# A change to a kernel

A Trainium2 kernel in Tile for eight cores. Each change is traced through the code before it is run; then its result is given, and at the end why.

## The inputs

From the reference program:

~~~python
kernel_name = 'mk_adaln_d1_jaxref_r8_e1b811'
~~~

The reference program's inputs, by name, type and shape, before any split over the cores:

~~~text
L0_attn_embeddings: bfloat16 [16, 256, 128]
L0_attn_guidance_trajectories: bfloat16 [64, 128]
L0_ffn_wqkv: bfloat16 [2, 128, 1536]
L0_ffn_q_scale: bfloat16 [2, 64]
L0_ffn_k_scale: bfloat16 [2, 64]
L0_ffn_wo: bfloat16 [2, 512, 128]
L0_ffn_ln_g: bfloat16 [2, 128]
L0_ffn_ln_b: bfloat16 [2, 128]
L0_ffn_w1: bfloat16 [2, 128, 682]
L0_ffn_b1: bfloat16 [2, 682]
L0_ffn_w2: bfloat16 [2, 341, 128]
L0_ffn_b2: bfloat16 [2, 128]
L0_c: bfloat16 [16, 128]
L0_wmod: bfloat16 [128, 768]
~~~

## The kernel

This version passes the check below. Parts that the changes do not touch are left out, as marked.

~~~python
import numpy as np
import ml_dtypes
import concourse.bass as bass
import concourse.tile as tile
from concourse import mybir
FP = mybir.dt.float32
BF = mybir.dt.bfloat16
HF = mybir.dt.float16
ACT = mybir.ActivationFunctionType
ALU = mybir.AluOpType
AX = mybir.AxisListType
B = 2
S = 256
D = 128
H = 8
HID = 341
CH = [(0, 114), (114, 114), (228, 113)]
NEG = -1.0e30
MESH = ("core_a", "core_b", "hbm")
def input_shard_spec():
    return {
        "L0_attn_embeddings": (MESH, None, None),
        "L0_c": (MESH, None),
    }
def _consts():
    cols = {}
    parts = []
    off = 0
    def add(name, a):
        nonlocal off
        a = np.asarray(a, np.float32)
        full = np.zeros((128, a.shape[1]), np.float32)
        full[: a.shape[0]] = a
        cols[name] = (off, a.shape[1])
        parts.append(full)
        off += a.shape[1]
# ... lines 37 to 56 left out
    early = off
    add("blk", r[:, None] // 32 == r[None, :] // 32)
    for q in range(4):
        s_ = np.zeros((128, 128))
        s_[r % 32 == q] = 1
        add("selm%d" % q, s_)
    def ok(i, j):
        return (i >= j) & (i <= j + 64)
# ... lines 65 to 79 left out
    for nm, f in (("tq", np.sqrt(8.0) * sc), ("tk", np.sqrt(8.0) / sc)):
        add(nm, np.tile(np.concatenate([-s_ * f, c * f, s_ * f], 1), (4, 1)))
    add("cen", np.eye(128) - 1.0 / 128)
    add("avg", np.full((128, 128), 1.0 / 128))
    return np.concatenate(parts, 1).astype(np.float16), masks, cols, early, e0
class PB:
    def __init__(self, name, dt=FP):
        self.name, self.dt, self.t, self.left = name, dt, None, 0
LAT = {"PE": 0.2, "DVE": 0.13, "ACT": 0.14, "POOL": 0.16}
class Plan:
    def __init__(self):
        self.ops = []
        self.need = []
        self.avail = {}
    def __call__(self, eng, cost, fn, r=(), w=(), need=0):
        self.ops.append((eng, cost, fn, list(r), list(w)))
        self.need.append(need)
    def solve(self, nbank=8):
        ops = self.ops
        n = len(ops)
        preds = [dict() for _ in range(n)]
        writers, readers = {}, {}
        banks = [[] for _ in range(n)]
        uses = {}
        base = [0.0] * n
        def dep(i, j):
            if i != j:
                a, b = ops[j][0], ops[i][0]
                lat = 0.0 if a == b == "PE" else LAT[a]
                if a != "PE" and b == "PE":
                    lat -= 0.08
                preds[i][j] = max(lat, 0.0)
        for i, (eng, cost, fn, r, w) in enumerate(ops):
            for k in r:
                if k in self.avail:
                    base[i] = max(base[i], self.avail[k])
                for j in writers.get(k, ()):
                    dep(i, j)
                readers.setdefault(k, []).append(i)
            for k in w:
                if isinstance(k, PB):
                    if k not in writers:
                        banks[i].append(k)
                    for j in writers.get(k, ()):
                        dep(i, j)
                rd = readers.pop(k, [])
                for j in rd:
                    dep(i, j)
                if [j for j in rd if j != i]:
                    writers[k] = []
                writers.setdefault(k, []).append(i)
            for k in set(x for x in r + w if isinstance(x, PB)):
                uses[k] = uses.get(k, 0) + 1
        succ = [[] for _ in range(n)]
        for i in range(n):
            for j, l in preds[i].items():
                succ[j].append((i, l))
        prio = [0.0] * n
        for i in range(n - 1, -1, -1):
            prio[i] = ops[i][1] + max([l + prio[k] for k, l in succ[i]], default=0.0)
        left = dict(uses)
        free = [0.0] * nbank
        efree = {"PE": 0.0, "DVE": 0.0, "ACT": 0.0, "POOL": 0.0}
        npred = [len(p) for p in preds]
        rt = list(base)
        ready = {e: [i for i in range(n) if npred[i] == 0 and ops[i][0] == e] for e in efree}
        out = []
        fin = [0.0] * n
        while len(out) < n:
            best = None
            for e, lst in ready.items():
                cand = []
                for i in lst:
                    st = max(rt[i], efree[e])
                    nb = len(banks[i])
                    if nb:
                        nb = max(nb, self.need[i])
                        if len(free) < nb:
                            continue
                        st = max(st, sorted(free)[nb - 1])
                    cand.append((st, i))
                if not cand:
                    continue
                m = min(cand)[0]
                st, i = min(((st, i) for st, i in cand if st <= m + 0.02), key=lambda x: -prio[x[1]])
                if best is None or (st, -prio[i]) < (best[0], -prio[best[1]]):
                    best = (st, i)
            assert best is not None, "no bank order"
            st, i = best
            eng, cost, fn, r, w = ops[i]
            ready[eng].remove(i)
            free.sort()
            del free[: len(banks[i])]
            f = st + cost
            efree[eng] = f
            fin[i] = f
            out.append((st, i))
            for k in set(x for x in r + w if isinstance(x, PB)):
                left[k] -= 1
                if left[k] == 0:
                    free.append(f + 0.15)
            for k, l in succ[i]:
                rt[k] = max(rt[k], f + l)
                npred[k] -= 1
                if npred[k] == 0:
                    ready[ops[k][0]].append(k)
        self.makespan = max(fin)
        self.order = [i for st, i in sorted(out)]
        self.start = dict((i, st) for st, i in out)
        return self.order
def P_(cols):
    return cols / 1200.0
def V_(cols, rate=1.04, ptr=0):
    return 0.065 + cols * rate / 1000.0 + 0.06 * ptr
def A_(cols, psum=True, ptr=0):
    return (0.05 if psum else 0.093) + cols * 0.000833 + 0.093 * ptr
def kernel(tc: tile.TileContext, ins: dict, outs: list) -> None:
    nc = tc.nc
    pe, dve, act, pool = nc.tensor, nc.vector, nc.scalar, nc.gpsimd
    blob, masks, cols, early, e0 = _consts()
    table = nc.inline_tensor(blob, name="const_blob")
# ... lines 201 to 207 left out
    ):
        def SB(name, shape, dt):
            return wp.tile(list(shape), dt, name=name)
# ... lines 211 to 214 left out
        G = SB("G", [64, D], BF)
# ... lines 216 to 224 left out
        def C(name):
            o, n = cols[name]
            return cst[:, o : o + n]
        nrow = 64 + 64 + 128 + 128 + 128 + 682
        rows = SB("rows", [1, 2, nrow], BF)
        o = 0
        ro = {}
        for nm, n in (("q_scale", 64), ("k_scale", 64), ("ln_g", 128), ("ln_b", 128), ("b2", 128), ("b1", 682)):
# ... lines 233 to 235 left out
        wqkv, wqk, wo, w1, w2 = [], [], [], [], []
# ... lines 237 to 260 left out
        def const(name, v, dt=FP, shape=(128, 1)):
            t = SB(name, shape, dt)
            dve.memset(t[:], v)
            return t
        onescol = const("onescol", 1.0, BF)
        ones = const("ones", 1.0, HF, (128, 128))
        eps = const("eps", 1e-5)
        tiny = const("tiny", 6e-20)
        ln256 = const("ln256", float(np.log(256.0)))
        one = const("one", 1.0, BF, (1, 1))
        xT = SB("xT", [128, 2, S], FP)
# ... lines 272 to 281 left out
        O = Plan()
        O.avail = {
            "x": 2.4, "c": 2.8, "wmod": 4.0, "cst0": 4.3, "G": 4.5, "cst1": 4.8, "rows": 8.5, "wqkv0": 6.0, "cst2": 8.2,
            "identb": 8.4, "msk": 8.9, "wo0": 9.6, "w10": 10.0, "w20": 10.6, "wqkv1": 12.0, "wo1": 12.5, "w11": 13.0, "w21": 13.5,
        }
        cpool = [0]
        def T(nm, shape=(128, 2), dt=FP):
            cpool[0] += 1
            return SB("%s_%d" % (nm, cpool[0]), shape, dt)
        def mm(out, l_, r_, start=True, stop=True, **kw):
            pe.matmul(out, l_, r_, start=start, stop=stop, **kw)
        th, den, om = T("th"), T("den"), T("om")
        scs = [T("sc", dt=BF) for _ in range(3)]
        O("ACT", A_(2, False), lambda: act.activation(th[:], cT[:], ACT.Exp, scale=-1.0), ["c"], ["th"])
        O("DVE", V_(2), lambda: dve.tensor_scalar(den[:], th[:], 1.0, None, ALU.add), ["th"], ["den"])
        O("DVE", V_(16), lambda: dve.reciprocal(den[:], den[:]), ["den"], ["den2"])
        O("DVE", V_(2), lambda: dve.tensor_mul(om[:], den[:], cT[:]), ["den2"], ["om0"])
        for q in range(3):
            O("DVE", V_(2), lambda q=q: dve.tensor_copy(scs[q][:], om[:]), ["om%d" % q], ["sc%d" % q])
            if q < 2:
                O("DVE", V_(2), lambda q=q: dve.tensor_sub(om[:], om[:], scs[q][:]), ["sc%d" % q], ["om%d" % (q + 1)])
        p_c = PB("p_c")
        for q in range(3):
            def f(q=q):
                for s in range(6):
                    mm(p_c.t[:, 2 * s : 2 * s + 2], wmod[:, s, :], scs[q][:], q == 0 and s == 0, q == 2, skip_group_check=True)
# ... lines 308 to 310 left out
        O("DVE", V_(12), lambda: dve.tensor_scalar(mod1[:], pcv(), 1.0, None, ALU.add), [p_c], ["mod1"])
        O("DVE", V_(12), lambda: dve.tensor_copy(modT[:], pcv()), [p_c], ["modT"])
        sgn, cgT, ca06 = T("sgn", (128, 2, 2)), T("cgT", (128, 2, 2)), T("ca06")
        O("DVE", V_(4), lambda: dve.tensor_scalar(sgn[:], modT[:, 2:6:3, :], 0.0, None, ALU.is_ge), ["modT"], ["sg0"])
        O("DVE", V_(4), lambda: dve.tensor_scalar(sgn[:], sgn[:], 2.0, -1.0, ALU.mult, ALU.add), ["sg0"], ["sg1"])
        O("DVE", V_(4), lambda: dve.tensor_mul(cgT[:], sgn[:], modT[:, 2:6:3, :]), ["sg1"], ["cg0"])
        O(
            "DVE", V_(4), lambda: dve.scalar_tensor_tensor(cgT[:], cgT[:], 0.25, sgn[:], ALU.max, ALU.mult), ["cg0"], ["cgT"],
        )
        O("DVE", V_(2), lambda: dve.tensor_scalar(ca06[:], mod1[:, 1, :], 0.6, None, ALU.mult), ["mod1"], ["ca06"])
        cg = T("cg", (128, 2, 2, D), HF)
        dgb = T("dgb", (128, 2, D), HF)
        for b in range(2):
# ... lines 324 to 328 left out
                    "DVE", V_(128, 0.26, 1), lambda dg=dg, src=src: dve.tensor_scalar(dg[:], ident, src, None, ALU.mult),
# ... lines 330 to 335 left out
            O(
                "ACT", A_(256), lambda p_m=p_m, b=b: act.copy(
                    cg[:, b, :, :], p_m.t[:, :256].rearrange("p (i d) -> p i d", i=2)
                ), [p_m], [("cg", b)],
# ... lines 340 to 343 left out
        O("DVE", V_(1), lambda: dve.tensor_scalar(gss[:], gss[:], 1e-16, None, ALU.max), ["gss"], ["gss2"])
        O("ACT", A_(1, False), lambda: act.activation(gl[:], gss[:], ACT.Ln), ["gss2"], ["gl"])
        O("ACT", A_(1, False), lambda: act.activation(grs[:], gl[:], ACT.Exp, scale=-0.5), ["gl"], ["grs"])
        O("DVE", V_(128, 0.26, 1), lambda: dve.tensor_scalar(gn[:], G[:], grs[:], None, ALU.mult), ["grs"], ["gn"])
        p_g = PB("p_g", HF)
        O("PE", P_(64), lambda: pe.transpose(p_g.t[:, :64], gn[:], ident[0:64, 0:64]), ["gn", "cst0"], [p_g])
        O("ACT", A_(64), lambda: act.copy(gnT[:], p_g.t[:, :64]), [p_g], ["gnT"])
        O("POOL", 0.5, lambda: pool.tensor_scalar(G4[:, :D], G[:], 0.4, None, ALU.mult), ["G"], ["G4"])
        for l in range(2):
            for j in range(2):
                for g in range(2):
                    O(
                        "POOL", 0.34, lambda l=l, j=j, g=g: pool.tensor_copy(
                            wqk[l][:, j, g, :, :, :], wqkv[l][:, j, 4 * g : 4 * g + 4, :, :].rearrange("k h r e -> k r h e")
                        ), ["wqkv%d" % l], [("wqk", l, j)],
                    )
        p_v = PB("p_v")
        colT = T("colT", (128, 2, 8))
        rep = T("rep", (1, 2, 4, 4, 32), BF)
        b1c = T("b1c", (114, 2, 6))
        for l in range(2):
            for j, nm in ((0, "q_scale"), (2, "k_scale")):
                for hf in range(2):
                    rr = rows[:, l, ro[nm] + 32 * hf : ro[nm] + 32 * hf + 32]
                    O(
                        "POOL", 0.23, lambda l=l, j=j, hf=hf, rr=rr: pool.tensor_copy(
                            rep[:, l, j + hf, :, :], rr[:, None, :].broadcast_to([1, 4, 32])
                        ), ["rows"], ["rep"],
                    )
        def f():
            first = True
            for l in range(2):
                for j in range(4):
                    mm(p_v.t[:, l * 8 + j : l * 8 + j + 1], rep[:, l, j, :, :], one[:], first, True, skip_group_check=True)
                    first = False
                for j, nm in ((4, "ln_g"), (5, "ln_b"), (6, "b2")):
                    mm(
                        p_v.t[:, l * 8 + j : l * 8 + j + 1], rows[:, l, ro[nm] : ro[nm] + 128], one[:], False, True,
                        skip_group_check=True,
                    )
                for hf in range(2):
                    for c, (c0, cn) in enumerate(CH):
                        f0 = ro["b1"] + hf * HID + c0
                        oo = 16 + l * 6 + hf * 3 + c
                        mm(p_v.t[:cn, oo : oo + 1], rows[:, l, f0 : f0 + cn], one[:], False, True, skip_group_check=True)
        O("PE", 1.7, f, ["rep", "rows"], [p_v])
        def f():
            act.copy(colT[:, :, 0:7], p_v.t[:, :16].rearrange("p (l c) -> p l c", l=2)[:, :, 0:7])
            pb = p_v.t[:, 16:28].rearrange("p (l h c) -> p l h c", l=2, h=2)
            bv = b1c.rearrange("p l (h c) -> p l h c", h=2)
            act.copy(bv[:, :, :, 0:2], pb[:114, :, :, 0:2])
            act.copy(bv[:113, :, :, 2:3], pb[:113, :, :, 2:3])
        O("ACT", 0.2, f, [p_v], ["colT"])
        tabs = [T("tab", (128, 2, 2, 512), HF) for l in range(2)]
        for l in range(2):
            for j, nm in ((1, "tk"), (0, "tq")):
                for hf in range(2):
                    src = C(nm)[:, 256:768] if hf == 0 else C(nm)[:, 0:512]
                    O(
                        "DVE", V_(512, 0.26, 1), lambda l=l, j=j, hf=hf, src=src: dve.tensor_scalar(
                            tabs[l][:, j, hf, :], src, colT[:, l, 2 * j + hf : 2 * j + hf + 1], None, ALU.mult
                        ), ["cst2", "colT"], [("tab", l, j, hf)],
                    )
        xn = T("xn", (128, 2, 2, D), HF)
# ... lines 408 to 411 left out
        hn = T("hn", (128, 2, 2, D), HF)
        def layernorm(src, dst, b, tg, keys, bcols):
            st_, mv, t, rs = T("bst", (128, 2, 6)), T("bmv", (128, 2, 2)), T("brl"), T("brs")
            for i in range(2):
                O("DVE", 0.2, lambda i=i: dve.bn_stats(st_[:, i, :], src[:, b, i, :]), keys(i), [(tg, "st", b, i)])
                O("DVE", 0.07, lambda i=i: dve.bn_aggr(mv[:, i, :], st_[:, i, :]), [(tg, "st", b, i)], [(tg, "mv", b)])
            O("ACT", 0.19, lambda: act.activation(t[:], mv[:, :, 1], ACT.Ln, bias=eps[:, 0:1]), [(tg, "mv", b)], [(tg, "l", b)])
            O("ACT", 0.1, lambda: act.activation(rs[:], t[:], ACT.Exp, scale=-0.5), [(tg, "l", b)], [(tg, "rs", b)])
            for i in range(2):
                O(
                    "DVE", bcols, lambda i=i: dve.tensor_scalar(
                        dst[:, b, i, :], src[:, b, i, :], mv[:, i, 0:1], rs[:, i : i + 1], ALU.subtract, ALU.mult
                    ), [(tg, "rs", b), (tg, "mv", b)], [(tg, "n", b, i)],
                )
        def front(b):
            layernorm(x, xn, b, "x", lambda i: ["x"], 0.22)
            xk = [("x", "n", b, 0), ("x", "n", b, 1)]
            p_d, p_dm, p_t = PB("p_d"), PB("p_dm"), PB("p_t")
            d = [C("d0"), C("d1")]
            def f():
                for i in range(2):
                    mm(p_d.t[:, :256], xn[:, b, i, :], d[i], i == 0, i == 1)
            O("PE", P_(512), f, xk + ["cst0"], [p_d])
            sqd, difT = T("sqd", (128, S), BF), T("difT", (128, S), HF)
            m1 = mod1[:, 1, b : b + 1]
            O("ACT", A_(256, True, 1), lambda: act.activation(sqd[:], p_d.t[:, :256], ACT.Square, scale=m1), [p_d, "mod1"], [("sqd", b)])
            O("DVE", V_(256, 1.04, 1), lambda: dve.tensor_scalar(difT[:], p_d.t[:, :256], m1, None, ALU.mult), [p_d, "mod1"], [("difT", b)])
            def f():
                for t in range(2):
                    ts = slice(t * 128, t * 128 + 128)
                    mm(p_dm.t[:, 128 + t : 129 + t], sqd[:, ts], onescol[:])
            O("PE", 0.06, f, [("sqd", b)], [p_dm])
            def f():
                for t in range(2):
                    ts = slice(t * 128, t * 128 + 128)
                    mm(p_dm.t[:, t * 64 : t * 64 + 64], difT[:, ts], gnT[:])
            O("PE", 0.11, f, [("difT", b), "gnT"], [p_dm])
            def f():
                for t in range(2):
                    for i in range(2):
                        mm(p_t.t[:, t * 128 : t * 128 + 128], d[i][:, t * 128 : t * 128 + 128], xn[:, b, i, :], i == 0, i == 1)
# ... lines 453 to 456 left out
            K = lambda *n: [(k, b) for k in n]
            O("DVE", V_(2), lambda: dve.tensor_scalar(msafe[:], mag2(), 1e-18, None, ALU.max), [p_dm], K("msafe"))
            O("DVE", V_(2), lambda: dve.tensor_scalar(val[:], mag2(), 1e-12, None, ALU.is_gt), [p_dm], K("val"))
# ... lines 460 to 464 left out
                "DVE", V_(128), lambda: dve.tensor_reduce(
                    dm[:], p_dm.t[:, :128].rearrange("p (k g) -> p k g", k=2), AX.X, ALU.max, negate=True
                ), [p_dm], K("dm"),
            )
            O("DVE", V_(2), lambda: dve.scalar_tensor_tensor(inv2[:], inv[:], 2.0, val[:], ALU.mult, ALU.mult), K("inv", "val"), K("inv2"))
            O("DVE", V_(2), lambda: dve.tensor_mul(nb[:], dm[:], inv2[:]), K("dm", "inv2"), K("nb"))
# ... lines 471 to 477 left out
            O("DVE", V_(2), lambda: dve.tensor_scalar(t1[:], ex[:], 1.0, None, ALU.add), K("ex"), K("t1"))
            O("DVE", V_(16), lambda: dve.reciprocal(t1[:], t1[:]), K("t1"), K("t2"))
            O("DVE", V_(2), lambda: dve.tensor_scalar(mw[:], t1[:], 2.0, -1.0, ALU.mult, ALU.add), K("t2"), K("mw"))
            O("DVE", V_(2), lambda: dve.scalar_tensor_tensor(alpha[:], mw[:], 0.5, inv2[:], ALU.mult, ALU.mult), K("mw", "inv2"), K("alpha"))
            O("POOL", 0.12, lambda: pool.tensor_copy(z[:, b, :, D : D + 1], mw[:, :, None]), K("mw"), K("z"))
            for t in range(2):
                O(
                    "DVE", V_(128, 1.04, 1), lambda t=t: dve.scalar_tensor_tensor(
                        z[:, b, t, :D], p_t.t[:, t * 128 : t * 128 + 128], alpha[:, t : t + 1], cg[:, b, 0, :], ALU.mult, ALU.mult
                    ), [p_t] + K("alpha", "cg"), K("z"),
# ... lines 488 to 491 left out
                    "DVE", 0.2, lambda t=t: dve.tensor_scalar(
                        eb[:, b, t, :], e[:, b, t, :], esum[:, t : t + 1], mw[:, t : t + 1], ALU.mult, ALU.mult
                    ), K("es", "mw"), K("eb"),
# ... lines 495 to 497 left out
            def f():
                for i in range(2):
                    mm(p_u.t[:64, 0:256], eb[:, b, i, :], w[i], i == 0, i == 1)
            O("PE", P_(512), f, K("eb") + ["cst1"], [p_u])
            U = T("U", (64, 256), HF)
            O("ACT", A_(256), lambda: act.copy(U[:], p_u.t[:64, 0:256]), [p_u], K("U"))
            pv_ = lambda: p_o.t[:, :258].rearrange("p (t d) -> p t d", t=2)
            def f():
                for t in range(2):
                    for i in range(2):
                        mm(pv_()[:, t, :], w[i][:, t * 128 : t * 128 + 128], z[:, b, i, :], t == 0 and i == 0, False, skip_group_check=True)
            O("PE", P_(516), f, K("z") + ["cst1"], [p_o], need=2)
            def f():
                for t in range(2):
                    mm(pv_()[:, t, :], U[:, t * 128 : t * 128 + 128], G4[:], False, True, skip_group_check=True)
            O("PE", P_(258), f, K("U") + ["G4"], [p_o])
            ws, tr = T("ws"), T("tr", (128, 2, D))
            O("DVE", V_(2), lambda: dve.tensor_scalar(ws[:], pv_()[:, :, D], 1e-8, None, ALU.max), [p_o], K("ws"))
# ... lines 516 to 518 left out
                    "DVE", V_(128, 1.04, 1), lambda t=t: dve.scalar_tensor_tensor(
                        tr[:, t, :], pv_()[:, t, :D], ws[:, t : t + 1], cg[:, b, 1, :], ALU.mult, ALU.mult
                    ), [p_o] + K("ws2", "cg"), [("tr", b, t)],
                )
                O("DVE", V_(128), lambda t=t: dve.tensor_add(x1[:, b, t, :], tr[:, t, :], x[:, b, t, :]), [("tr", b, t)], [("x1", b, t)])
# ... lines 524 to 529 left out
            O(
                "DVE", V_(256, 1.04, 2), lambda: dve.tensor_scalar(
                    xsh[0][:64, b, :].rearrange("p (t i) -> p i t", i=2), ph(slice(0, 64)), sc_[:64, :], bi[:64, :], ALU.mult, ALU.add
                ), [p_h], [("xs", 0, b)],
            )
            def f():
                pp_ = ph(slice(64, 128))
                act.activation(
                    xsh[0][64:128, b, 1:256:2], pp_[:, 0, :], ACT.Identity, scale=sc_[64:128, :], bias=bi[64:128, :]
                )
                act.activation(
                    xsh[0][64:128, b, 2:256:2], pp_[:, 1, :127], ACT.Identity, scale=sc_[64:128, :], bias=bi[64:128, :]
                )
            O("ACT", 0.68, f, [p_h], [("xs", 0, b)])
            O(
                "DVE", V_(256, 1.04, 2), lambda: dve.tensor_scalar(
                    xT[:, b, :].rearrange("p (t i) -> p i t", i=2), ph(slice(0, 128)), sc_, bi, ALU.mult, ALU.add
                ), [p_h], [("xT", b)],
            )
        idr = msk[:, 0:128].rearrange("p (a q) -> p a q", a=2)
        mr = msk[:, 128:640].rearrange("p (a t k) -> p a t k", a=2, t=2)
        rot_ = [T("rot", (128, 2, 2, 512), HF) for b in range(2)]
        sq_ = [[T("sq", (128, 2, 512), BF) for j in range(2)] for b in range(2)]
        lss_ = [[T("lss", (128, 512)) for j in range(2)] for b in range(2)]
        rb_ = [[T("rb", (128, 512)) for j in range(2)] for b in range(2)]
        X_ = [[T("X", (128, 2, 512), HF) for j in range(2)] for b in range(2)]
        mAB = [[[T("mAB", (128, 2, 2, 256), HF) for h in range(2)] for j in range(2)] for b in range(2)]
        P__ = [T("P", (128, 4, 512), HF) for b in range(2)]
        on_ = [T("on", (128, 2, H, 64), HF) for b in range(2)]
        oT_ = [T("oT", (128, 4, 256), HF) for b in range(2)]
        mT_ = [T("mT", (128, 128), BF) for b in range(2)]
        def attention(l, b):
            xk = ("xs", 2 * l, b)
            xs = xsh[2 * l][:, b, :]
            rot, P, on, oT, mT = rot_[b], P__[b], on_[b], oT_[b], mT_[b]
            setL = ["setL%d" % l]
            for j in (1, 0):
                sq, lss, rb, X = sq_[b][j], lss_[b][j], rb_[b][j], X_[b][j]
                px = [PB("p_qk") for _ in range(2)]
                for hf in range(2):
                    def f(hf=hf, j=j, px=px):
                        for g in range(2):
                            mm(px[hf].t[:, g * 256 : g * 256 + 256], wqk[l][:, j, g, hf, :, :], xs)
                    O("PE", P_(512), f, [xk, ("wqk", l, j)], [px[hf]], need=3 - hf)
                    O("ACT", A_(512), lambda hf=hf, sq=sq, px=px: act.activation(sq[:, hf, :], px[hf].t[:], ACT.Square), [px[hf]], [("sq", b, j, hf)])
                p_r = PB("p_r")
                for hf in range(2):
                    O(
                        "PE", P_(512), lambda hf=hf, sq=sq, p_r=p_r: mm(p_r.t[:], C("blk"), sq[:, hf, :], hf == 0, hf == 1),
                        [("sq", b, j, hf), "cst2"], [p_r],
                    )
                O(
                    "ACT", A_(512, True, 1), lambda lss=lss, p_r=p_r: act.activation(lss[:], p_r.t[:], ACT.Ln, scale=65536.0, bias=tiny[:, 0:1]),
                    [p_r] + setL, [("lss", b, j)],
                )
                O(
                    "ACT", A_(512, False, 1), lambda lss=lss, rb=rb: act.activation(rb[:], lss[:], ACT.Exp, scale=-0.5, bias=ln256[:, 0:1]),
                    [("lss", b, j)], [("rb", b, j)],
                )
                for hf in range(2):
                    O(
                        "DVE", V_(512), lambda hf=hf, X=X, rb=rb, px=px: dve.scalar_tensor_tensor(
                            X[:, hf, :], rb[:], 1e12, px[hf].t[:], ALU.min, ALU.mult
                        ), [px[hf], ("rb", b, j)], [("X", b, j, hf)],
                    )
                    def f(hf=hf, X=X, j=j):
                        xin = X[:, hf, :].rearrange("p (g t) -> p g t", g=2)
                        tb = tabs[l][:, j, hf, :].rearrange("p (r t) -> p r t", r=2)
                        dve.tensor_tensor(
                            mAB[b][j][hf][:], xin[:, None, :, :].broadcast_to([128, 2, 2, 256]),
                            tb[:, :, None, :].broadcast_to([128, 2, 2, 256]), ALU.mult,
                        )
                    O("DVE", V_(1024, 0.52), f, [("X", b, j, hf), ("tab", l, j, hf)], [("mAB", b, j)])
                O(
                    "DVE", V_(1024, 0.52), lambda j=j: dve.tensor_add(
                        rot[:, j, :, :], mAB[b][j][0].rearrange("p r g t -> p r (g t)"), mAB[b][j][1].rearrange("p r g t -> p r (g t)")
                    ), [("mAB", b, j)], [("rot", b, j)],
                )
            for i, t0 in enumerate((0, 64, 128)):
                p = PB("p_v2")
                O("PE", P_(512), lambda p=p, t0=t0: mm(p.t[:], xs[:, t0 : t0 + 128], wqkv[l][:, 2, :, :, :]), [xk, "wqkv%d" % l], [p])
                O(
                    "ACT", A_(512), lambda p=p, i=i: act.copy(vaug[b][i][:, :, 0:64], p.t.rearrange("p (h d) -> p h d", h=H)),
                    [p], [("vaug", b, i)],
                )
            def rv(j, hh, r, g, t0, n):
                return rot[32 * hh : 32 * hh + 32, j, r, g * 256 + t0 : g * 256 + t0 + n]
            pss = [PB("p_s%d" % hh) for hh in range(4)]
            def f():
                for ab in range(2):
                    for par in range(2):
                        for hh in range(4):
                            hs = slice(32 * hh, 32 * hh + 32)
                            if par == 0:
                                rhs = mr[hs, ab, None, :, :].broadcast_to([32, 2, 2, 128])
                            else:
                                rhs = mr[hs, ab, 1, None, :].broadcast_to([32, 4, 128])
                            mm(
                                pss[hh].t[64 * par : 64 * par + 64, :], idr[hs, ab, :], rhs, ab == 0, False,
                                tile_position=(32 * hh, 64 * par), skip_group_check=True,
                            )
            O("PE", P_(1024) + 0.11, f, [("X", b, 0, 1), ("X", b, 1, 1), "msk"], pss)
            def f():
                for g in range(2):
                    for p_ in range(2):
                        for r in range(2):
                            for par in range(2):
                                for hh in range(4):
                                    k0 = 0 if p_ == 0 else 64 + 64 * par
                                    mm(
                                        pss[hh].t[64 * par : 64 * par + 64, g * 256 + p_ * 128 : g * 256 + p_ * 128 + 128],
                                        rv(0, hh, r, g, 128 * p_ + 64 * par, 64), rv(1, hh, r, g, k0, 128),
                                        False, r == 1, tile_position=(32 * hh, 64 * par), skip_group_check=True,
                                    )
# ... lines 644 to 646 left out
                    "DVE", V_(512), lambda hh=hh: dve.tensor_reduce(
                        mt_in[b][:, 32 * hh : 32 * hh + 4], pss[hh].t.rearrange("p (k n) -> p k n", k=4), AX.X, ALU.max, negate=True
                    ), [pss[hh]], [("mt", b)],
                )
            p_mt = PB("p_mt", BF)
            O("PE", P_(128), lambda: pe.transpose(p_mt.t[:, :128], mt_in[b][:], identb[:]), [("mt", b), "identb"], [p_mt, ("pmt", b)])
            O("DVE", V_(128, 0.52), lambda: dve.tensor_copy(mT[:], p_mt.t[:, :128]), [p_mt], [("mT", b)])
            pst = [PB("p_st%d" % hh) for hh in range(4)]
            def f():
                for ab in range(2):
                    for typ in (1, 0):
                        for hh in range(4):
                            hs = slice(32 * hh, 32 * hh + 32)
                            ov = pst[hh].t.rearrange("p (g w q) -> p g w q", g=2, w=4)
                            w0, nw = (1, 3) if typ else (0, 1)
                            mm(
                                ov[:, :, w0 : w0 + nw, :], mr[hs, ab, typ, :],
                                idr[hs, ab, None, None, :].broadcast_to([32, 2, nw, 64]),
                                ab == 0 and typ == 1, False, tile_position=(32 * hh, 0), skip_group_check=True,
                            )
                for g in range(2):
                    for q0, n, k0 in ((0, 128, 0), (128, 64, 64), (192, 64, 128)):
                        for r in range(2):
                            for hh in range(4):
                                mm(
                                    pst[hh].t[:, g * 256 + q0 : g * 256 + q0 + n], rv(1, hh, r, g, k0, 128), rv(0, hh, r, g, q0, n),
                                    False, False, tile_position=(32 * hh, 0), skip_group_check=True,
                                )
            O("PE", P_(2048) + 0.11, f, [("rot", b, 0), ("rot", b, 1), ("pmt", b)], pst)
            def f():
                for g in range(2):
                    for p_ in range(2):
                        for hh in range(4):
                            hs = slice(32 * hh, 32 * hh + 32)
                            mm(
                                pst[hh].t[:, g * 256 + p_ * 128 : g * 256 + p_ * 128 + 128],
                                C("selm%d" % (2 * g + p_))[hs, :], mT[hs, :],
                                False, True, tile_position=(32 * hh, 0), skip_group_check=True,
                            )
            O("PE", P_(512) + 0.11, f, [("mT", b)], pst)
            for hh in range(4):
                O("ACT", A_(512), lambda hh=hh: act.activation(P[:, hh, :], pst[hh].t[:], ACT.Exp), [pst[hh]], [("P", b)])
            vk = [("vaug", b, i) for i in range(3)]
            for p_ in range(2):
                for g in range(2):
                    p_o = PB("p_o2")
                    def f(p_=p_, g=g, p_o=p_o):
                        for hh in range(4):
                            for par in range(2):
                                ki = 0 if p_ == 0 else 1 + par
                                q0 = g * 256 + 128 * p_ + 64 * par
                                mm(
                                    p_o.t[64 * par : 64 * par + 64, hh * 65 : hh * 65 + 65],
                                    P[:, hh, q0 : q0 + 64], vaug[b][ki][:, 4 * g + hh, :], tile_position=(0, 64 * par),
                                )
# ... lines 702 to 705 left out
                    O(
                        "DVE", V_(256), lambda pv=pv, rd=rd, p_=p_, g=g: dve.tensor_tensor(
                            on[:, p_, 4 * g : 4 * g + 4, :], pv()[:, :, :64], rd[:, :, None].broadcast_to([128, 4, 64]), ALU.mult
                        ), [p_o, ("rd", b, p_, g)], [("on", b, p_, g)],
                    )
            for p_ in range(2):
                p_t = PB("p_ot", HF)
                for g in range(2):
                    def f(p_=p_, p_t=p_t, g=g):
                        for c in range(2 * g, 2 * g + 2):
                            pe.transpose(p_t.t[:, c * 128 : c * 128 + 128], on[:, p_, 2 * c : 2 * c + 2, :], ident)
                    O("PE", P_(256), f, [("on", b, p_, g)], [p_t])
                O(
                    "ACT", A_(512), lambda p_=p_, p_t=p_t: act.copy(
                        oT[:, :, 128 * p_ : 128 * p_ + 128], p_t.t[:, :512].rearrange("p (c t) -> p c t", c=4)
                    ), [p_t], [("oT", b, p_)],
                )
            p_y = PB("p_y")
            for p_ in range(2):
                def f(p_=p_):
                    for c in range(4):
                        ts = slice(128 * p_, 128 * p_ + 128)
                        mm(p_y.t[:, ts], wo[l][:, c, :], oT[:, c, ts], c == 0, c == 3)
                O("PE", P_(512), f, [("oT", b, p_), "wo%d" % l], [p_y])
            dst = xsh[2 * l + 1]
            kd = ("xs", 2 * l + 1, b)
            O("DVE", V_(256), lambda: dve.tensor_add(dst[:64, b, :], xT[:64, b, :], p_y.t[:64, :256]), [p_y, ("xT", b)], [kd])
            O(
                "DVE", V_(256), lambda: dve.tensor_add(dst[64:128, b, 1:], xT[64:128, b, :255], p_y.t[64:128, :255]),
                [p_y, ("xT", b)], [kd],
            )
            O("DVE", V_(256), lambda: dve.tensor_add(xT[:, b, :], xT[:, b, :], p_y.t[:, :256]), [p_y, ("xT", b)], [("xT", b)])
        csq_ = [T("csq", (128, 256), BF) for b in range(2)]
        lnv_ = [T("lnv", (128, 256)) for b in range(2)]
        rst_ = [T("rst", (128, 256)) for b in range(2)]
        h_ = [T("h", (128, 256), HF) for b in range(2)]
        hid_ = [T("hid", (114, 3, 256), HF) for b in range(2)]
        ga_ = [[T("ga", (114, 256), HF) for c in range(3)] for b in range(2)]
        xo_ = [T("xo", (128, 256), HF) for b in range(2)]
        mine = [SB("mine%d" % b, [128, 2 * D], BF) for b in range(2)]
        def ffn_a(l, b):
            xs = xsh[2 * l + 1][:, b, :]
            p_c, p_var = PB("p_cen"), PB("p_var")
            K = lambda *n: [(k, b) for k in n]
            csq, lnv, rst, h = csq_[b], lnv_[b], rst_[b], h_[b]
            O("PE", P_(256), lambda: mm(p_c.t[:, :256], C("cen"), xs), [("xs", 2 * l + 1, b), "cst2"], [p_c], need=2)
            O("ACT", A_(256), lambda: act.activation(csq[:], p_c.t[:, :256], ACT.Square), [p_c], K("csq"))
            O("PE", P_(256), lambda: mm(p_var.t[:, :256], C("avg"), csq[:]), K("csq"), [p_var])
            O("ACT", A_(256, True, 1), lambda: act.activation(lnv[:], p_var.t[:, :256], ACT.Ln, bias=eps[:, 0:1]), [p_var], K("lnv"))
            O("ACT", A_(256, False), lambda: act.activation(rst[:], lnv[:], ACT.Exp, scale=-0.5), K("lnv"), K("rst"))
            O("DVE", V_(256), lambda: dve.tensor_mul(h[:], p_c.t[:, :256], rst[:]), [p_c] + K("rst"), K("h0"))
            O(
                "DVE", V_(256, 0.26, 2), lambda: dve.tensor_scalar(h[:], h[:], colT[:, l, 4:5], colT[:, l, 5:6], ALU.mult, ALU.add),
                K("h0") + ["colT"], K("h"),
            )
        def ffn_b(l, b):
            h, hid = h_[b], hid_[b]
            K = lambda *n: [(k, b) for k in n]
            for c, (c0, cn) in enumerate(CH):
                p_g = PB("p_gg")
                ga = ga_[b][c]
                def f(p_g=p_g, c0=c0, cn=cn):
                    mm(p_g.t[:cn, :256], w1[l][:, HID + c0 : HID + c0 + cn], h[:])
                    mm(p_g.t[:cn, 256:], w1[l][:, c0 : c0 + cn], h[:])
                O("PE", P_(512), f, K("h") + ["w1%d" % l], [p_g])
                O(
                    "ACT", A_(256, True, 1), lambda p_g=p_g, ga=ga, c=c, cn=cn: act.activation(
                        ga[:cn, :], p_g.t[:cn, :256], ACT.Gelu, bias=b1c[:cn, l, 3 + c : 4 + c]
                    ), [p_g, "setG%d" % l], [("ga", b, c), ("gelu", l)],
                )
                O(
                    "DVE", V_(256, 1.04, 1), lambda p_g=p_g, ga=ga, c=c, cn=cn: dve.scalar_tensor_tensor(
                        hid[:cn, c, :], p_g.t[:cn, 256:], b1c[:cn, l, c : c + 1], ga[:cn, :], ALU.add, ALU.mult
                    ), [p_g, ("ga", b, c)], [("hid", b, c)],
                )
            p_y = PB("p_y2")
            for c, (c0, cn) in enumerate(CH):
                O(
                    "PE", P_(256), lambda c=c, cn=cn: mm(p_y.t[:, :256], w2[l][:cn, c, :], hid[:cn, c, :], c == 0, c == 2),
                    [("hid", b, c), "w2%d" % l], [p_y],
                )
            if l == 0:
                dst = xsh[2]
                kd = ("xs", 2, b)
                O(
                    "DVE", V_(256, 1.04, 1), lambda: dve.scalar_tensor_tensor(
                        dst[:64, b, :], p_y.t[:64, :256], colT[:64, l, 6:7], xT[:64, b, :], ALU.add, ALU.add
                    ), [p_y, ("xT", b)], [kd],
                )
                O(
                    "DVE", V_(256, 1.04, 1), lambda: dve.scalar_tensor_tensor(
                        dst[64:128, b, 1:], p_y.t[64:128, :255], colT[64:128, l, 6:7], xT[64:128, b, :255], ALU.add, ALU.add
                    ), [p_y, ("xT", b)], [kd],
                )
                O(
                    "DVE", V_(256, 1.04, 1), lambda: dve.scalar_tensor_tensor(
                        xT[:, b, :], p_y.t[:, :256], colT[:, l, 6:7], xT[:, b, :], ALU.add, ALU.add
                    ), [p_y, ("xT", b)], [("xT", b)],
                )
                return
            xo = xo_[b]
            O(
                "DVE", V_(256, 1.04, 1), lambda: dve.scalar_tensor_tensor(
                    xo[:], p_y.t[:, :256], colT[:, l, 6:7], xT[:, b, :], ALU.add, ALU.add
                ), [p_y, ("xT", b)], K("xo"),
            )
            p_z = PB("p_z")
            O("DVE", V_(128, 0.26, 1), lambda: dve.tensor_scalar(dgb[:, b, :], ident, cgT[:, 1, b : b + 1], None, ALU.mult), ["cgT"], K("dgb"))
            def f():
                for i in range(2):
                    mm(p_z.t[:, 128 * i : 128 * i + 128], xo[:, i:256:2], dgb[:, b, :])
            O("PE", P_(256), f, K("xo", "dgb"), [p_z])
            O(
                "DVE", V_(256), lambda: dve.tensor_add(
                    mine[b][:], p_z.t[:, :256], x1[:, b, :, :].rearrange("p i d -> p (i d)")
                ), [p_z], K("mine"),
            )
        for b in range(2):
            front(b)
        for l in range(2):
            for b in range(2):
                attention(l, b)
                ffn_a(l, b)
            O(
                "ACT", 1.28, lambda: act.preload_act_table_set("gelu_and_others"),
                [("rst", 0), ("rst", 1)], ["setG%d" % l],
            )
            for b in range(2):
                ffn_b(l, b)
            if l == 0:
                O("ACT", 1.28, lambda: act.preload_act_table_set("natural_log_exp_and_others"), [("gelu", 0)], ["setL1"])
        order = O.solve()
        print("PLAN", O.makespan)
        ET = mybir.EngineType
        with tc.manual_schedule(engines={ET.PE, ET.DVE, ET.Activation, ET.Pool}):
            for i in order:
                eng, cost, fn, r, w = O.ops[i]
                for k in w:
                    if isinstance(k, PB) and k.t is None:
                        k.t = pp.tile([128, 512 if k.dt == FP else 1024], k.dt, tag="s", name=k.name, bufs=8)
                fn()
        every = SB("every", [128, 2, 8, 2 * D], BF)
        with tc.collective(replica_groups=[list(range(8))], shared_outs=[every[:]], sems=2) as cc:
            for b in range(2):
# ... lines 850 to 856 left out
~~~

## The check

Each version is built for the chip and then run in the instruction-level simulator with its race detector on. The run must end, and the outputs must be finite and agree with the reference within bounds. A version can fail by a data race, a semaphore race, a deadlock, NaN or inf, wrong values, a read of memory that it has not written, or a refusal by the build. The simulator fills memory that was never written with NaN and refuses most reads of bytes that still belong to an earlier tile. Tile gives a tile its slot at its first write; tiles of one tag take their slots in the order in which the code first writes them, while other ready work may be reordered; a deadlock over slots is found when the kernel is built. The race detector takes semaphore waits and drains, with what follows from them, as order. Queue order serves between TensorE's matmuls and transposes, except in the row-tile case below; on another engine it does not order a compute instruction's write after an earlier compute instruction's read, whatever the distance. It also counts as data races, when nothing orders them, two engines on one PSUM bank and 32-partition quadrant, reads included; two matmuls from different row tiles of one tiling mode into one bank and quadrant; and two Pool instructions in which different Q7 cores both read or both write the same 16 partitions, the cores being counted from each operand's start partition. A wait on an engine's compute instruction covers its earlier compute instructions. Most reads of SBUF or PSUM bytes last written under another tensor's name are refused, padding included.

## Change 1, to the kernel above

~~~diff
--- before.py
+++ after.py
@@ -90,11 +90,17 @@
     def __init__(self):
         self.ops = []
         self.need = []
+        self.aset = []
+        self.tag = []
+        self.cur = None
         self.avail = {}
-    def __call__(self, eng, cost, fn, r=(), w=(), need=0):
+    def __call__(self, eng, cost, fn, r=(), w=(), need=0, aset=None):
         self.ops.append((eng, cost, fn, list(r), list(w)))
         self.need.append(need)
-    def solve(self, nbank=8):
+        self.aset.append(aset)
+        self.tag.append(self.cur)
+    def solve(self, nbank=8, bias=None):
+        bias = bias or {}
         ops = self.ops
         n = len(ops)
         preds = [dict() for _ in range(n)]
@@ -137,6 +143,8 @@
         prio = [0.0] * n
         for i in range(n - 1, -1, -1):
             prio[i] = ops[i][1] + max([l + prio[k] for k, l in succ[i]], default=0.0)
+        prio = [p + bias.get(t, 0.0) for p, t in zip(prio, self.tag)]
+        cur_set = "L"
         left = dict(uses)
         free = [0.0] * nbank
         efree = {"PE": 0.0, "DVE": 0.0, "ACT": 0.0, "POOL": 0.0}
@@ -157,6 +165,8 @@
                         if len(free) < nb:
                             continue
                         st = max(st, sorted(free)[nb - 1])
+                    if e == "ACT" and self.aset[i] not in (None, cur_set):
+                        st += 1.28
                     cand.append((st, i))
                 if not cand:
                     continue
@@ -168,6 +178,8 @@
             st, i = best
             eng, cost, fn, r, w = ops[i]
             ready[eng].remove(i)
+            if eng == "ACT" and self.aset[i]:
+                cur_set = self.aset[i]
             free.sort()
             del free[: len(banks[i])]
             f = st + cost
@@ -370,13 +382,20 @@
                             rep[:, l, j + hf, :, :], rr[:, None, :].broadcast_to([1, 4, 32])
                         ), ["rows"], ["rep"],
                     )
+        lbc = T("lbc", (128, 2), BF)
+        p_l = PB("p_l")
+        def f():
+            for l in range(2):
+                mm(p_l.t[:, l : l + 1], rows[:, l, ro["ln_b"] : ro["ln_b"] + 128], one[:], l == 0, True, skip_group_check=True)
+        O("PE", 0.15, f, ["rows"], [p_l])
+        O("ACT", A_(2), lambda: act.copy(lbc[:], p_l.t[:, 0:2]), [p_l], ["lbc"])
         def f():
             first = True
             for l in range(2):
                 for j in range(4):
                     mm(p_v.t[:, l * 8 + j : l * 8 + j + 1], rep[:, l, j, :, :], one[:], first, True, skip_group_check=True)
                     first = False
-                for j, nm in ((4, "ln_g"), (5, "ln_b"), (6, "b2")):
+                for j, nm in ((4, "ln_g"), (6, "b2")):
                     mm(
                         p_v.t[:, l * 8 + j : l * 8 + j + 1], rows[:, l, ro[nm] : ro[nm] + 128], one[:], False, True,
                         skip_group_check=True,
@@ -385,8 +404,10 @@
                     for c, (c0, cn) in enumerate(CH):
                         f0 = ro["b1"] + hf * HID + c0
                         oo = 16 + l * 6 + hf * 3 + c
-                        mm(p_v.t[:cn, oo : oo + 1], rows[:, l, f0 : f0 + cn], one[:], False, True, skip_group_check=True)
-        O("PE", 1.7, f, ["rep", "rows"], [p_v])
+                        c1 = hf * HID + c0
+                        mm(p_v.t[:cn, oo : oo + 1], rows[:, l, f0 : f0 + cn], one[:], False, False, skip_group_check=True)
+                        mm(p_v.t[:cn, oo : oo + 1], w1[l][:, c1 : c1 + cn], lbc[:, l : l + 1], False, True, skip_group_check=True)
+        O("PE", 2.5, f, ["rep", "rows", "lbc", "w10", "w11"], [p_v])
         def f():
             act.copy(colT[:, :, 0:7], p_v.t[:, :16].rearrange("p (l c) -> p l c", l=2)[:, :, 0:7])
             pb = p_v.t[:, 16:28].rearrange("p (l h c) -> p l h c", l=2, h=2)
@@ -394,6 +415,12 @@
             act.copy(bv[:, :, :, 0:2], pb[:114, :, :, 0:2])
             act.copy(bv[:113, :, :, 2:3], pb[:113, :, :, 2:3])
         O("ACT", 0.2, f, [p_v], ["colT"])
+        w1s = [T("w1s", (128, 2 * HID), HF) for l in range(2)]
+        for l in range(2):
+            O(
+                "POOL", 1.9, lambda l=l: pool.tensor_scalar(w1s[l][:], w1[l][:], colT[:, l, 4:5], None, ALU.mult),
+                ["colT", "w1%d" % l], ["w1s%d" % l],
+            )
         tabs = [T("tab", (128, 2, 2, 512), HF) for l in range(2)]
         for l in range(2):
             for j, nm in ((1, "tk"), (0, "tq")):
@@ -562,7 +589,6 @@
             xk = ("xs", 2 * l, b)
             xs = xsh[2 * l][:, b, :]
             rot, P, on, oT, mT = rot_[b], P__[b], on_[b], oT_[b], mT_[b]
-            setL = ["setL%d" % l]
             for j in (1, 0):
                 sq, lss, rb, X = sq_[b][j], lss_[b][j], rb_[b][j], X_[b][j]
                 px = [PB("p_qk") for _ in range(2)]
@@ -580,11 +606,11 @@
                     )
                 O(
                     "ACT", A_(512, True, 1), lambda lss=lss, p_r=p_r: act.activation(lss[:], p_r.t[:], ACT.Ln, scale=65536.0, bias=tiny[:, 0:1]),
-                    [p_r] + setL, [("lss", b, j)],
+                    [p_r], [("lss", b, j)], aset="L",
                 )
                 O(
                     "ACT", A_(512, False, 1), lambda lss=lss, rb=rb: act.activation(rb[:], lss[:], ACT.Exp, scale=-0.5, bias=ln256[:, 0:1]),
-                    [("lss", b, j)], [("rb", b, j)],
+                    [("lss", b, j)], [("rb", b, j)], aset="L",
                 )
                 for hf in range(2):
                     O(
@@ -601,7 +627,7 @@
                         )
                     O("DVE", V_(1024, 0.52), f, [("X", b, j, hf), ("tab", l, j, hf)], [("mAB", b, j)])
                 O(
-                    "DVE", V_(1024, 0.52), lambda j=j: dve.tensor_add(
+                    "POOL", 1.8, lambda j=j: pool.tensor_add(
                         rot[:, j, :, :], mAB[b][j][0].rearrange("p r g t -> p r (g t)"), mAB[b][j][1].rearrange("p r g t -> p r (g t)")
                     ), [("mAB", b, j)], [("rot", b, j)],
                 )
@@ -685,7 +711,7 @@
                             )
             O("PE", P_(512) + 0.11, f, [("mT", b)], pst)
             for hh in range(4):
-                O("ACT", A_(512), lambda hh=hh: act.activation(P[:, hh, :], pst[hh].t[:], ACT.Exp), [pst[hh]], [("P", b)])
+                O("ACT", A_(512), lambda hh=hh: act.activation(P[:, hh, :], pst[hh].t[:], ACT.Exp), [pst[hh]], [("P", b)], aset="L")
             vk = [("vaug", b, i) for i in range(3)]
             for p_ in range(2):
                 for g in range(2):
@@ -751,13 +777,9 @@
             O("PE", P_(256), lambda: mm(p_c.t[:, :256], C("cen"), xs), [("xs", 2 * l + 1, b), "cst2"], [p_c], need=2)
             O("ACT", A_(256), lambda: act.activation(csq[:], p_c.t[:, :256], ACT.Square), [p_c], K("csq"))
             O("PE", P_(256), lambda: mm(p_var.t[:, :256], C("avg"), csq[:]), K("csq"), [p_var])
-            O("ACT", A_(256, True, 1), lambda: act.activation(lnv[:], p_var.t[:, :256], ACT.Ln, bias=eps[:, 0:1]), [p_var], K("lnv"))
-            O("ACT", A_(256, False), lambda: act.activation(rst[:], lnv[:], ACT.Exp, scale=-0.5), K("lnv"), K("rst"))
-            O("DVE", V_(256), lambda: dve.tensor_mul(h[:], p_c.t[:, :256], rst[:]), [p_c] + K("rst"), K("h0"))
-            O(
-                "DVE", V_(256, 0.26, 2), lambda: dve.tensor_scalar(h[:], h[:], colT[:, l, 4:5], colT[:, l, 5:6], ALU.mult, ALU.add),
-                K("h0") + ["colT"], K("h"),
-            )
+            O("ACT", A_(256, True, 1), lambda: act.activation(lnv[:], p_var.t[:, :256], ACT.Ln, bias=eps[:, 0:1]), [p_var], K("lnv"), aset="L")
+            O("ACT", A_(256, False), lambda: act.activation(rst[:], lnv[:], ACT.Exp, scale=-0.5), K("lnv"), K("rst"), aset="L")
+            O("DVE", V_(256), lambda: dve.tensor_mul(h[:], p_c.t[:, :256], rst[:]), [p_c] + K("rst"), K("h"))
         def ffn_b(l, b):
             h, hid = h_[b], hid_[b]
             K = lambda *n: [(k, b) for k in n]
@@ -765,13 +787,13 @@
                 p_g = PB("p_gg")
                 ga = ga_[b][c]
                 def f(p_g=p_g, c0=c0, cn=cn):
-                    mm(p_g.t[:cn, :256], w1[l][:, HID + c0 : HID + c0 + cn], h[:])
-                    mm(p_g.t[:cn, 256:], w1[l][:, c0 : c0 + cn], h[:])
-                O("PE", P_(512), f, K("h") + ["w1%d" % l], [p_g])
+                    mm(p_g.t[:cn, :256], w1s[l][:, HID + c0 : HID + c0 + cn], h[:])
+                    mm(p_g.t[:cn, 256:], w1s[l][:, c0 : c0 + cn], h[:])
+                O("PE", P_(512), f, K("h") + ["w1s%d" % l], [p_g])
                 O(
                     "ACT", A_(256, True, 1), lambda p_g=p_g, ga=ga, c=c, cn=cn: act.activation(
                         ga[:cn, :], p_g.t[:cn, :256], ACT.Gelu, bias=b1c[:cn, l, 3 + c : 4 + c]
-                    ), [p_g, "setG%d" % l], [("ga", b, c), ("gelu", l)],
+                    ), [p_g], [("ga", b, c)], aset="G",
                 )
                 O(
                     "DVE", V_(256, 1.04, 1), lambda p_g=p_g, ga=ga, c=c, cn=cn: dve.scalar_tensor_tensor(
@@ -821,19 +843,14 @@
                 ), [p_z], K("mine"),
             )
         for b in range(2):
+            O.cur = (b, 0)
             front(b)
         for l in range(2):
             for b in range(2):
+                O.cur = (b, l + 1)
                 attention(l, b)
                 ffn_a(l, b)
-            O(
-                "ACT", 1.28, lambda: act.preload_act_table_set("gelu_and_others"),
-                [("rst", 0), ("rst", 1)], ["setG%d" % l],
-            )
-            for b in range(2):
                 ffn_b(l, b)
-            if l == 0:
-                O("ACT", 1.28, lambda: act.preload_act_table_set("natural_log_exp_and_others"), [("gelu", 0)], ["setL1"])
         order = O.solve()
         print("PLAN", O.makespan)
         ET = mybir.EngineType
~~~

### Trace

1. The hunks, in order.
   - Plan gains `aset`, `tag`, `cur` and `bias`. `solve` adds 1.28 to an ACT candidate whose set differs from `cur_set`.
   - New `lbc` [128,2] BF and PSUM tile `p_l` (tag "s", one bank), filled by two K=1 matmuls and copied by ACT.
   - The p_v filler: the row list becomes `((4, "ln_g"), (6, "b2"))`. Each b1 column gets a second matmul with `w1[l]` and `lbc`, and the op now reads "lbc", "w10" and "w11".
   - New `w1s[l]` [128, 682] HF, written by Pool from `w1[l]` and `colT[:, l, 4:5]`.
   - The `setL`, `setG` and `gelu` keys go, and `aset` marks replace them. The rot add moves from DVE to Pool.
   - `ffn_a` drops its affine step, so `h` is written once. `ffn_b` reads `w1s`.
   - `O.cur` tags are set, both `preload_act_table_set` ops are removed, and `ffn_b` moves into the b loop.

2. Plan. `O.solve()` is called without `bias`, so `bias or {}` is empty and `prio` keeps its values. The lists `need`, `aset` and `tag` each grow once per call, so they index alike. The +1.28 enters `st`, from which `f`, `efree` and `fin` follow; predecessors still gate readiness. The output is sorted by start time, and a successor's `rt` is at least its predecessor's finish, since `lat` is clamped at 0. Nothing here breaks data order.

3. `lbc` and `p_l`. Matmul l=0 writes column 0 with start true, and l=1 writes column 1 with start false. Is column 1 overwritten or added onto? The Trainium skill's PSUM page states that `first_mm` clears the bits of the whole 2 KiB bank over the quadrants written; both outputs cover 128 partitions, so column 1's bit is clear and the matmul overwrites. The operands are K=1 rows [1,128] and `one` [1,1], both BF. ACT copies exactly columns 0:2, both written, into `lbc`, whose two columns are later read as `lbc[:, l : l + 1]`. Key "lbc" ties ACT to the PE reader. This hunk is sound.

4. The b1 columns. For l=0, hf=0, c=0: `oo`=16, `f0`=ro["b1"], `c1`=0, cn=114. The first matmul has K=1 and the second K=128, both into `p_v.t[:114, 16:17]`. A middle trip, l=0, hf=1, c=1: `oo`=20, `c1`=341+114=455. The last, l=1, hf=1, c=2: `oo`=16+6+3+2=27, `c1`=341+228=569, cn=113, ending at 682, the width of `w1[l]`. The bits were cleared by the first matmul (l=0, j=0, start true, 128 partitions), so the first of each pair overwrites and sets its bit, and the second adds. The K=1 operands start at partition 0 and the K=128 operands cover the whole array, so these are not two row tiles of one tiling mode. The ACT reader of 16:28 sees written partitions: 114 for c=0 and 1, 113 for c=2. The added bias W1ᵀ·ln_b is the right algebra for the removed affine.

5. The row-vector columns of `p_v`. The lines:
   `for j, nm in ((4, "ln_g"), (6, "b2")):`
   `mm(p_v.t[:, l * 8 + j : l * 8 + j + 1], ...)`
   For l=0 the columns written are 0, 1, 2, 3 (from `rep`), then 4 and 6. For l=1: 8, 9, 10, 11, then 12 and 14. Before the change, j=5 also filled columns 5 and 13 with ln_b; now it goes only to `p_l`.

6. What reads those columns? The unchanged ACT line is
   `act.copy(colT[:, :, 0:7], p_v.t[:, :16].rearrange("p (l c) -> p l c", l=2)[:, :, 0:7])`.
   It expands to columns 0..6 for l=0 and 8..14 for l=1. Columns 5 and 13 are inside the read, 128 partitions × 4 bytes each.
   - Could another matmul into this tile reach them? The other writes start at column 16. Every output is one column wide, so none spills.
   - Could start=True on the first matmul fill them? The PSUM page says only the bits are cleared, and unwritten bytes keep their old data. No zero is written.
   - Could another writer of `p_v` exist? After the filler, the ops naming it are the ACT copies. No memset of it appears, and the tile is created in the issue loop by `pp.tile(...)` with no fill.
   So the copy reads two columns that the tile never wrote. If the slot held an earlier tile that covered that column, such as a [128, 256] product, the bytes still belong to that tile; if no one wrote there, they hold NaN fill. Either way this is a read of memory not written under this name.

7. Does it matter that `colT[:, l, 5:6]` is no longer consumed? The affine that used it is removed, leaving 0..3 (tabs), 4 (`w1s`) and 6 (b2). The values at index 5 therefore cannot reach an output. The refusal concerns the read itself, however, and ACT performs that on every schedule, since the access pattern is fixed.

8. `w1s`. Pool reads `w1[l]` and the [128,1] fp32 scalar `colT[:, l, 4:5]`, all in SBUF, which GpSimd may access. Column 4 holds ln_g, written. It writes 682 columns, the widest read being `HID + c0 + cn` = 341+228+113 = 682. Keys "colT" and "w1s%d" order it on both sides. Growth is 2 × 1364 bytes per partition, which is small.

9. rot add on Pool. Three SBUF operands of HF, all starting at partition 0, so core k keeps its own 16 partitions. `("mAB", b, j)` orders the DVE writes before it and `("rot", b, j)` the PE reads after it. The next layer's DVE write of `mAB` follows as a reader dependency.

10. ACT sets. Without the preload ops, Gelu and Ln/Exp depend on loads placed before the activations; the ScalarE page says a compiler pass normally puts one before every activation that needs it. That costs time and is not a value fault. Waits on "setG" and "setL" carried only table order; the data keys (`p_g`, `h`, `rst`) remain.

11. Banks. `p_l` takes one and is released after its copy. `p_v` now waits for w11 at 13.0, so `tabs` come later; whether `solve` still finds an order cannot be timed by hand with lines of `front` left out, and nothing printed shows a cycle.

12. Weighing. The certain fault is step 6: ACT reads columns 5 and 13 of `p_v`, whose only writer was removed, and this happens early, before any attention tables. The bank-order doubt in step 11 is only possible. A NaN label is unlikely, since the refusal concerns the read itself, whether or not the value is used. The forecast is a refused read of unwritten or foreign bytes.

Verdict before the run: it reads memory that it has not written, or goes out of bounds (chance of passing: 4 in 100).

### Result

The version read memory that it had not written, or went out of bounds.

~~~text
concourse.bass_interp.WorkerFailure: Worker process crashed during simulation: 1 (exit code 1), 2 (exit code 1), 3 (exit code 1), 4 (exit code 1), 5 (exit code 1), 6 (exit code 1), 7 (exit code 1), 8 (exit code 1)
Worker 1 raised RuntimeError: Attempt to read data for psum tensor p_v_536 (id: 16) accessed memory that's potentially conflicting with
- p_m_468 (line 862, id: 11)
(The other workers' errors are in this exception's `raised`, and on stderr.)
~~~

## Trying a fix

Steps 5 and 6 found it: the `0:7` copy reads columns 5 and 13 of `p_v_536`, whose `ln_b` fill was dropped. Worker 1 names `p_m_468` as the bank's earlier owner. The copy must skip those columns; nothing printed uses `colT` column 5.

~~~diff
--- before.py
+++ after.py
@@ -410,5 +410,7 @@
         O("PE", 2.5, f, ["rep", "rows", "lbc", "w10", "w11"], [p_v])
         def f():
-            act.copy(colT[:, :, 0:7], p_v.t[:, :16].rearrange("p (l c) -> p l c", l=2)[:, :, 0:7])
+            pc = p_v.t[:, :16].rearrange("p (l c) -> p l c", l=2)
+            act.copy(colT[:, :, 0:5], pc[:, :, 0:5])
+            act.copy(colT[:, :, 6:7], pc[:, :, 6:7])
             pb = p_v.t[:, 16:28].rearrange("p (l h c) -> p l h c", l=2, h=2)
             bv = b1c.rearrange("p l (h c) -> p l h c", h=2)
~~~

The two copies read columns 0 to 4, 6, 8 to 12 and 14, all written by this tile's matmuls on 128 partitions, so the refusal goes. One more small ACT instruction under the same key changes no order. What could remain is hidden behind the first stop: rounding in `w1s`, a left-out reader of `colT` column 5, or the moved Pool add. Each looks unlikely, and the folded bias is algebraically right. Chance of passing: 85 in 100.

The patched version passed the check.

The run confirms that columns 5 and 13 were the refused read and that no second fault that the check can see was behind it; the patched version was not run on a chip. The patch leaves column 5 of `colT` unwritten, so the pass also speaks against a reader of it in the lines left out. The patch cures the fault: the stray read is gone, no order is added, and the change is kept whole, for one more small ACT copy. Restoring the `ln_b` entry in the row list would also serve, at the price of two matmuls whose results nothing printed uses.

## Why change 1 failed

The rule is in the stated check: most reads of bytes last written under another tensor's name are refused, whether or not the value is used, and this ACT copy is such a read. Before the change, the `(5, "ln_b")` entry wrote both columns under `p_v`'s own name, so the seven-column slice held no gap.

On a chip, `colT` columns 5 would receive stale bytes, but the only printed consumer, the affine with `colT[:, l, 5:6]`, was removed; the remaining reads use 0 to 3, 4 and 6. Only the checker objects.

The trace in hindsight. Steps 5 and 6 decided it, and both hold. Step 6 left open whether the bytes would be fill or an earlier tile's; the message settles the second. Step 11's doubt about a bank order is settled too, as the failing version was already built and simulated. The sums in steps 4 and 8 hold. The patched version passed with the folded bias, `w1s` and the Pool add in place, so none of them hid a second fault that the check can see.

To carry over. When a write that fills part of a tile is dropped, list the parts still written and compare them with every slice that reads the tile, even where the value read is no longer used.
